# A change to a kernel

A Trainium2 kernel in raw Bass for eight cores. Each change is traced through the code before it is run; then its result is given, and at the end why.

## The inputs

From the reference program:

~~~python
kernel_name = 'mk_seq_preln_d1_jaxref_1024_80472a'
def setup_inputs(seed: int = 0):
    np.random.seed(seed)
    _w = jnp.asarray
    def _L0_attn_setup():
        import jax, jax.numpy as jnp
        import numpy as np
        B, S, D, H, DH, FF = (4, 4096, 1024, 16, 64, 4096)
        EPS = 1e-06
        def _layer_norm(x, g, b):
            m = jnp.mean(x, axis=-1, keepdims=True)
            v = jnp.mean(jnp.square(x - m), axis=-1, keepdims=True)
            return (x - m) * jax.lax.rsqrt(v + 1e-05) * g + b
        key = jax.random.key(seed)
        ks = jax.random.split(key, 8)
        s = 0.02
        return {'src': jax.random.normal(ks[0], (B, S, D), dtype=jnp.float32), 'Wq': jax.random.normal(ks[1], (D, H * DH), dtype=jnp.float32) * s, 'bq': jnp.zeros((H * DH,), jnp.float32), 'Wk': jax.random.normal(ks[2], (D, H * DH), dtype=jnp.float32) * s, 'bk': jnp.zeros((H * DH,), jnp.float32), 'Wv': jax.random.normal(ks[3], (D, H * DH), dtype=jnp.float32) * s, 'bv': jnp.zeros((H * DH,), jnp.float32), 'Wo': jax.random.normal(ks[4], (H * DH, D), dtype=jnp.float32) * s, 'bo': jnp.zeros((D,), jnp.float32), 'W1': jax.random.normal(ks[5], (D, FF), dtype=jnp.float32) * s, 'b1': jnp.zeros((FF,), jnp.float32), 'W2': jax.random.normal(ks[6], (FF, D), dtype=jnp.float32) * s, 'b2': jnp.zeros((D,), jnp.float32), 'g1': jnp.ones((D,), jnp.float32), 'be1': jnp.zeros((D,), jnp.float32), 'g2': jnp.ones((D,), jnp.float32), 'be2': jnp.zeros((D,), jnp.float32)}
    _L0_attn_in = _L0_attn_setup()
    def _L0_ffn_setup():
        import jax, jax.numpy as jnp
        import numpy as np
        R = 64
        key = jax.random.key(seed)
        k1, k2, k3 = jax.random.split(key, 3)
        B, S, D_IN, D_OUT = (8, 4096, 1024, 1024)
        x = jax.random.normal(k1, (B, S, D_IN), dtype=jnp.float32)
        weight = jax.random.normal(k2, (D_OUT, D_IN), dtype=jnp.float32) * (1.0 / np.sqrt(D_IN))
        disha = jax.random.normal(k3, (R, D_OUT), dtype=jnp.float32) * 0.01
        return {'x': x, 'weight': weight, 'disha': disha}
    _L0_ffn_in = _L0_ffn_setup()
    _d = {
        "L0_attn_src": _L0_attn_in["src"],
        "L0_attn_Wq": _L0_attn_in["Wq"],
        "L0_attn_bq": _L0_attn_in["bq"],
        "L0_attn_Wk": _L0_attn_in["Wk"],
        "L0_attn_bk": _L0_attn_in["bk"],
        "L0_attn_Wv": _L0_attn_in["Wv"],
        "L0_attn_bv": _L0_attn_in["bv"],
        "L0_attn_Wo": _L0_attn_in["Wo"],
        "L0_attn_bo": _L0_attn_in["bo"],
        "L0_attn_W1": _L0_attn_in["W1"],
        "L0_attn_b1": _L0_attn_in["b1"],
        "L0_attn_W2": _L0_attn_in["W2"],
        "L0_attn_b2": _L0_attn_in["b2"],
        "L0_attn_g1": _L0_attn_in["g1"],
        "L0_attn_be1": _L0_attn_in["be1"],
        "L0_attn_g2": _L0_attn_in["g2"],
        "L0_attn_be2": _L0_attn_in["be2"],
        "L0_ffn_weight": _L0_ffn_in["weight"],
        "L0_ffn_disha": _L0_ffn_in["disha"],
    }
    _x0 = _d["L0_attn_src"]
    _d["L0_attn_src"] = jax.random.normal(jax.random.fold_in(jax.random.key(seed), 1), (8, 4096, 1024), dtype=_x0.dtype)
    del _x0
    return _d
~~~

## The kernel

This version passes the check below. Parts that the changes do not touch are left out, as marked.

~~~python
import contextlib
import numpy as np
import ml_dtypes
import concourse.bass as bass
import concourse.mybir as mybir
from concourse.bass_utils import run_bass_kernel_spmd
F32 = mybir.dt.float32
BF16 = mybir.dt.bfloat16
U8 = mybir.dt.uint8
AF = mybir.ActivationFunctionType
ALU = mybir.AluOpType
S, D, P, T, H, DH, FF = 4096, 1024, 128, 32, 16, 64, 4096
NCH = D // P
NFCH = FF // P
NSUP = T // 2
LAG = 5
HALF = 512
EPS_LN = 1e-5
EPS_Z = 1e-6
BF = np.dtype(ml_dtypes.bfloat16)
def build_nc():
# ... lines 22 to 29 left out
    wf_d = nc.dram_tensor("WfT", [D, D], F32, kind="ExternalInput").ap()
    dsh_d = nc.dram_tensor("disha2", [P, D], F32, kind="ExternalInput").ap()
    bqb_d = nc.dram_tensor("bqr", [P, D], F32, kind="ExternalInput").ap()
    bvc_d = nc.dram_tensor("bvc", [P, NCH], F32, kind="ExternalInput").ap()
    b1_d = nc.dram_tensor("b1c", [P, NFCH], F32, kind="ExternalInput").ap()
    bkb_d = nc.dram_tensor("bkr", [P, D], F32, kind="ExternalInput").ap()
    bob_d = nc.dram_tensor("bor", [P, D], F32, kind="ExternalInput").ap()
    b2b_d = nc.dram_tensor("b2r", [P, D], F32, kind="ExternalInput").ap()
    g1_d = nc.dram_tensor("g1r", [P, D], F32, kind="ExternalInput").ap()
    be1_d = nc.dram_tensor("be1r", [P, D], F32, kind="ExternalInput").ap()
    g2_d = nc.dram_tensor("g2r", [P, D], F32, kind="ExternalInput").ap()
# ... lines 41 to 46 stand in the diff
    ARENA = 227072
    es = contextlib.ExitStack()
    with es:
        arena = es.enter_context(nc.sbuf_tensor("arena", [P, ARENA], U8))
        av = arena.ap()
        def VF(off, n):
            return av[:, off:off + 4 * n].bitcast(F32)
        def VB(off, n):
            return av[:, off:off + 2 * n].bitcast(BF16)
        def chunks(v):
            return v.rearrange("p (c s) -> p c s", c=NCH)
        w2_v = [VB(2048 * c, D) for c in range(NFCH)]
        REG = [65536 + 16384 * r for r in range(6)]
        w1_v = [chunks(VB(REG[j], NCH * D)) for j in range(4)]
        m_v = chunks(VB(REG[4], NCH * D))
        wf_v = chunks(VB(REG[5], NCH * D))
# ... lines 63 to 65 left out
        wo_v = chunks(VB(REG[2], NCH * D))
        W = 163840
        srcT = [chunks(VB(REG[3], NCH * 512)), chunks(VB(REG[3] + 8192, NCH * 512))]
# ... lines 69 to 71 left out
        xbst = VF(W + 16384, D)
        be2b = VF(W + 20480, D)
        kbf = [VB(W + 24576, D), VB(W + 26624, D)]
        vbf = [VB(W + 28672, D), VB(W + 30720, D)]
        srcbf = [VB(W + 32768, D), VB(W + 34816, D)]
# ... lines 77 to 82 stand in the diff
        eqs, eqj = VB(W + 53248, D), VB(W + 32768, D)
        xe = [VF(2048 * (16 + 2 * k), D) for k in range(6)]
        kx = [VB(2048 * 28, D), VB(2048 * 29, D)]
        zf1, ebf1 = VF(2048 * 14, D), VB(2048 * 30, D)
        slot = [VF(W + 4096 * k, D) for k in range(6)]
# ... lines 88 to 91 left out
        dsh2 = g2b
# ... lines 93 to 95 left out
        qT = [chunks(v) for v in qf]
        nT = chunks(VB(W + 55296, D))
        nTf = VF(W + 55296, HALF)
        pr0, pr0b, pr1 = VF(W + 16384, D), VF(W + 45056, D), VF(W + 40960, D)
        b2b = VB(W + 32768, D)
        ksr = VB(W + 59392, D)
        kvz = VB(W + 55296, D)
# ... lines 103 to 106 left out
        identb = VB(o, P)
        onesb = VB(o + 256, P)
        b1c = VF(o + 512, NFCH)
# ... lines 110 to 114 left out
        bvc = VF(o + 1088, NCH)
# ... lines 116 to 118 left out
        mvt = [VF(o + 1456 + 8 * k, 2) for k in range(2)]
        mvx = [VF(o + 1472 + 8 * k, 2) for k in range(2)]
        ru = [VF(o + 1488 + 4 * k, 1) for k in range(2)]
        rt = [VF(o + 1496 + 4 * k, 1) for k in range(2)]
# ... lines 123 to 126 left out
        psY = es.enter_context(nc.psum_tensor("psY", [P, 2048], F32))
        psH = es.enter_context(nc.psum_tensor("psH", [P, 1024], F32))
        psS = es.enter_context(nc.psum_tensor("psS", [P, 1024], F32))
        psK, psV = psY[:, 0:1024], psY[:, 1024:2048]
        ybank = [psY[:, 512 * k:512 * (k + 1)] for k in range(4)]
# ... lines 132 to 138 stand in the diff
        s_id, s_const, s_rows = sema("id_in"), sema("const_in"), sema("rows_in")
        s_wk = [sema("wk_in%d" % w) for w in range(NCH)]
# ... lines 141 to 144 left out
        s_x01, s_xeo, s_be2 = [sema("x0_out"), sema("x1_out")], sema("xe_out"), sema("be2_in")
        s_xbst = sema("xb_out")
        s_qst, s_qn = [sema("q_out0"), sema("q_out1")], [sema("q_in0"), sema("q_in1")]
        s_qt = [sema("qT0"), sema("qT1")]
# ... lines 149 to 155 stand in the diff
        a_mem, a_bn, a_var, a_ln, a_rstd = (sema("a_mem"), sema("a_bn"), sema("a_var"),
                                            sema("a_ln"), sema("a_rstd"))
        a_src, a_tr, a_ev, a_k, a_v, a_z = (sema("a_src"), sema("a_tr"), sema("a_ev"),
                                            sema("a_k"), sema("a_v"), sema("a_z"))
# ... lines 160 to 166 stand in the diff
            sema("f_nm"), sema("f_m"), sema("f_me"), sema("f_md"), sema("f_pr"), sema("f_mem"))
        b_h, b_g, b_y, b_yd = sema("b_h"), sema("b_g"), sema("b_y"), sema("b_yd")
        b_src, b_bo, b_at, b_t, b_bnt, b_mvt, b_rt = (sema("b_src"), sema("b_bo"), sema("b_at"),
                                                      sema("b_t"), sema("b_bnt"), sema("b_mvt"),
                                                      sema("b_rt"))
        b_gt, b_x1, b_x1b, b_b2, b_tx, b_xT = (sema("b_gt"), sema("b_x1"), sema("b_x1b"),
# ... lines 173 to 178 stand in the diff
            sema("b_bnx"), sema("b_mvx"), sema("b_rx"), sema("b_n"), sema("b_tn"), sema("b_nT"),
            sema("b_wf"), sema("b_o"))
        e_cen, e_tn, e_nT, s_oe = sema("e_cen"), sema("e_tn"), sema("e_nT"), sema("oe_out")
        b_ws, b_et, b_eu, b_ex = sema("b_ws"), sema("b_et"), sema("b_eu"), sema("b_ex")
# ... lines 183 to 188 left out
        def q_raw(j, sub):
            if j < 2:
                return slot[5].bitcast(BF16)[:, sub * D:(sub + 1) * D]
            return qf[1] if sub == 0 else home(j, 1).bitcast(BF16)[:, 0:D]
        def k_bank(t):
            return [psK, psV, psH.ap(), psK][t] if t < 4 else psK
        def v_bank(t):
# ... lines 196 to 201 stand in the diff
            return s_x[t if t < 8 else t % 2]
        def x_done(eng, t):
            eng.wait_ge(x_sem(t), 16 if t < 8 else 16 * (t // 2 - 2))
# ... lines 205 to 210 left out
        def k_free(eng, t, done):
            if t >= 6:
                eng.wait_ge(done, t - 1)
            elif t >= 4:
                eng.wait_ge(done, t - 3)
        def sync_a(sy):
# ... lines 217 to 230 left out
            def src_turn(t):
                g, lo = t // 4, (t % 4) * P
                sy.wait_ge(a_src, t + 1)
                if t >= 8:
                    sy.wait_ge(a_q, t - 7)
# ... lines 236 to 238 left out
            sy.dma_start(identb[:, :], idb_d).then_inc(s_id, 16)
# ... lines 240 to 246 left out
            sy.wait_ge(s_wv[NCH - 1], 16)
# ... lines 248 to 254 stand in the diff
            src_turn(6)
# ... lines 256 to 269 left out
        def pool_a(gp):
            def k_sum(t):
                gp.wait_ge(a_kb, t + 1)
                if t == 0:
                    gp.tensor_copy(kacc[:, :], kbf[0][:, :]).then_inc(a_ks, 1)
                else:
                    gp.wait_ge(a_ks, t)
                    gp.tensor_tensor(kacc[:, :], kacc[:, :], k_buf(t)[:, :],
                                     ALU.add).then_inc(a_ks, 1)
            def w2_load(c):
                gp.dma_start(w2_v[c][:, :], w2_d[c * P:(c + 1) * P, :]).then_inc(s_w2, 16)
# ... lines 281 to 286 stand in the diff
                    w = t - 8
                    gp.dma_start(wo_v[:, w, :], wo_d[w * P:(w + 1) * P, :]).then_inc(s_wo, 16)
                elif 16 <= t < 24:
# ... lines 290 to 300 left out
            gp.wait_ge(a_kb, 4)
# ... lines 302 to 306 left out
                    w_load(t)
# ... lines 308 to 319 stand in the diff
        def act_a(sc):
            def rstd(t):
                sc.wait_ge(a_var, t + 1)
                sc.activation(r0c[:, t:t + 1], r0c[:, t:t + 1], AF.Ln, bias=EPS_LN).then_inc(a_ln, 1)
                sc.wait_ge(a_ln, t + 1)
                sc.activation(r0c[:, t:t + 1], r0c[:, t:t + 1], AF.Exp,
                              scale=-0.5).then_inc(a_rstd, 1)
            def k_exp(t):
                sc.wait_ge(a_z, t + 1)
                if t >= 4:
                    sc.wait_ge(a_kb, t)
                elif t >= 2:
                    sc.wait_ge(a_kb, t - 1)
# ... lines 333 to 374 left out
            rstd(7)
# ... lines 376 to 381 stand in the diff
                    src_scaled(t + 3)
                q_store(sc, t - LAG)
        def q_in(v, t):
            v.wait_ge(a_q, t + 1)
            if t == 0:
                v.wait_ge(a_bq, 1)
            else:
                v.wait_ge(a_qt, t)
            v.tensor_tensor(zfq[:, :], psS[:, :], bq1b[:, :], ALU.add).then_inc(a_qz, 1)
        def q_out(v, t):
            v.wait_ge(a_qe, t + 1)
            if t >= 2:
# ... lines 394 to 401 stand in the diff
            v.scalar_tensor_tensor(nm0c[:, :], m0c[:, :], -1.0, r0c[:, :], ALU.mult,
                                   ALU.mult).then_inc(f_nm, 1)
            v.wait_ge(a_ks, T - 2)
# ... lines 405 to 408 left out
            v.tensor_tensor(kalo[:, :], kacc[:, :], kahi[:, :], ALU.subtract).then_inc(f_lo, 1)
        def dve_a(v):
# ... lines 411 to 490 left out
            v.tensor_scalar(bq1b[:, :], bq1b[:, :], 1.0, None, ALU.add).then_inc(a_bq, 1)
            for t in range(5, T):
# ... lines 493 to 497 left out
                elif t < T - 2:
                    x_be2(t + 2)
                k_out(t)
                q_in(v, t - LAG)
# ... lines 502 to 507 stand in the diff
            g, lo = t // 4, (t % 4) * P
# ... lines 509 to 520 stand in the diff
            q_half(te, t, 0)
            q_half(te, t, 1)
        def kv_sum(te, t):
            te.wait_ge(a_kb, t + 1)
            te.wait_ge(a_vb, t + 1)
            for c in range(NCH):
                ii = te.matmul(psH[:, c * P:(c + 1) * P], vbf[t % 2][:, c * P:(c + 1) * P],
                               k_buf(t)[:, c * P:(c + 1) * P],
                               start=(t == 0 and c in (0, 4)), stop=(t == T - 1 and c in (3, 7)))
            ii.then_inc(a_kv, 1)
# ... lines 531 to 617 left out
        def src_norm(sc, j, sub):
            t = 2 * j + sub
            sc.wait_ge(s_xs[sub], 16 * (j + 1))
            sc.activation(home(j, sub)[:, :], home(j, sub)[:, :], AF.Identity,
                          bias=nm0c[:, t:t + 1], scale=r0c[:, t:t + 1]).then_inc(b_src, 1)
        def bo_add(gp, j, sub):
            gp.wait_ge(b_src, 2 * j + sub + 1)
            gp.tensor_tensor(home(j, sub)[:, :], home(j, sub)[:, :], bob[:, :],
# ... lines 626 to 633 stand in the diff
            ii.then_inc(b_at, 1)
        def t_add(v, j, sub, nh, bank):
            half = home(j, sub)[:, nh * HALF:(nh + 1) * HALF]
            v.wait_ge(b_at, 4 * j + 2 * sub + nh + 1)
            v.wait_ge(b_bo, 2 * j + sub + 1)
            v.tensor_tensor(half, bank, half, ALU.add).then_inc(b_t, 1)
        def t_stats(v, j, sub):
# ... lines 641 to 645 left out
            v.bn_aggr(mvt[sub][:, :], bnst[sub][:, :, :]).then_inc(b_mvt, 1)
        def t_rstd(gp, j, sub):
            gp.wait_ge(b_mvt, 2 * j + sub + 1)
            gp.tensor_scalar(rt[sub][:, :], mvt[sub][:, 1:2], EPS_LN, None,
                             ALU.add).then_inc(b_et, 1)
            gp.wait_ge(b_et, 2 * j + sub + 1)
            gp.tensor_tensor(rt[sub][:, :], rt[sub][:, :], mhc[:, :], ALU.pow).then_inc(b_rt, 1)
        def x1(v, j, sub):
            n, hm = 2 * j + sub + 1, home(j, sub)
            v.wait_ge(b_mvt, n)
            v.scalar_tensor_tensor(hm[:, :], hm[:, :], mvt[sub][:, 0:1], g1b[:, :], ALU.subtract,
                                   ALU.mult).then_inc(b_gt, 1)
            v.wait_ge(b_gt, n)
            v.wait_ge(b_rt, n)
            v.scalar_tensor_tensor(hm[:, :], hm[:, :], rt[sub][:, 0:1], be1b[:, :], ALU.mult,
                                   ALU.add).then_inc(b_x1, 1)
# ... lines 662 to 671 left out
        def b2_add(gp, j, sub):
            gp.wait_ge(b_x1b, 2 * j + sub + 1)
            gp.wait_ge(b_x1, 2 * j + sub + 1)
            gp.tensor_tensor(home(j, sub)[:, :], home(j, sub)[:, :], b2b[:, :],
                             ALU.add).then_inc(b_b2, 1)
# ... lines 677 to 686 left out
        def x1_tr(te, j, sub, bank):
            te.wait_ge(b_x1b, 2 * j + sub + 1)
            for c in range(NCH):
                ii = te.transpose(bank[:, c * P:(c + 1) * P], nb[:, c * P:(c + 1) * P],
                                  identb[:, :])
            ii.then_inc(b_tx, 1)
        def x1_out(sc, j, sub, bank):
            sc.wait_ge(b_tx, 2 * j + sub + 1)
            if j == 1:
                sc.wait_ge(b_qh, 4)
            sc.activation(x1T[j % 2][:, :, sub * P:(sub + 1) * P], chunks(bank),
                          AF.Copy).then_inc(b_xT, 1)
        def q_load(sy, j, sub):
            sy.dma_start(q_raw(j, sub)[:, :], q_d[2 * j + sub]).then_inc(s_qn[sub], 16)
# ... lines 701 to 708 stand in the diff
        def q_scale(v, j, sub, done):
            n, q = 2 * j + sub + 1, q_raw(j, sub)
            v.wait_ge(b_den, done)
# ... lines 712 to 717 left out
            v.tensor_tensor(qh, qh, zb, ALU.mult).then_inc(b_qh, 1)
        def q_tile(v, j, sub):
            v.wait_ge(s_qn[sub], 16 * (j + 1))
            q = q_raw(j, sub)
            if j == 1:
                if sub == 1:
                    v.wait_ge(b_den, 3)
                else:
                    v.wait_ge(a_qt, T)
# ... lines 727 to 730 left out
            else:
# ... lines 732 to 738 stand in the diff
                    v.wait_ge(b_den, 4 + n)
                for h in range(2):
                    v.tensor_tensor(prod[h], q[:, h * HALF:(h + 1) * HALF],
                                    ksr[:, h * HALF:(h + 1) * HALF], ALU.mult).then_inc(b_pr, 1)
# ... lines 743 to 791 left out
        def n_norm(v, j, sub):
# ... lines 793 to 800 left out
            v.tensor_scalar(nb[:, :], home(j, sub)[:, :], mvx[sub][:, 0:1], rx[sub][:, 0:1],
                            ALU.subtract, ALU.mult).then_inc(b_n, 1)
        def final(te, j, sub, nh, bank):
            te.wait_ge(s_tn[sub], 16 * (j + 1))
            for c in range(NCH):
                ii = te.matmul(bank, nT[:, c, :], wf_v[:, c, nh * HALF:(nh + 1) * HALF],
                               start=(c == 0), stop=(c == NCH - 1))
            ii.then_inc(b_wf, 1)
        def o_add(v, j, sub, nh, bank):
            half = home(j, sub)[:, nh * HALF:(nh + 1) * HALF]
            v.wait_ge(b_wf, 4 * j + 2 * sub + nh + 1)
            v.tensor_tensor(half, bank, half, ALU.add).then_inc(b_o, 1)
        def o_store(sy, j, sub):
# ... lines 814 to 832 stand in the diff
            x_in(sy, 0, 0)
            x_in(sy, 0, 1)
            for sub in range(2):
                sy.wait_ge(s_qst[sub], 16)
                q_load(sy, 0, sub)
            sy.wait_ge(a_kv, T)
# ... lines 839 to 858 stand in the diff
            gp.dma_start(bob[:, :], bob_d).then_inc(s_bo, 16)
            gp.wait_ge(a_k, T)
            for w in range(NCH):
# ... lines 862 to 869 stand in the diff
            for sub in range(2):
# ... lines 871 to 913 stand in the diff
                x, y = r * DH, (r + 1) * DH
                bcol = bvc[x:y, :]
# ... lines 916 to 918 left out
            v.wait_ge(a_kv, T)
# ... lines 920 to 923 left out
                                ALU.add).then_inc(f_kvz, 1)
# ... lines 925 to 947 stand in the diff
            v.wait_ge(b_mvt, n)
            v.scalar_tensor_tensor(hm[:, :], hm[:, :], mvt[1][:, 0:1], g1b[:, :], ALU.subtract,
                                   ALU.mult).then_inc(b_gt, 1)
            v.wait_ge(b_gt, n)
            v.wait_ge(b_rt, n)
# ... lines 953 to 990 stand in the diff
                if part is kbf[1]:
                    te.wait_ge(a_kb, T)
                for nh in range(2):
                    ii = te.matmul(psK[:, nh * 512:(nh + 1) * 512], onesb[:, :],
                                   part[:, nh * 512:(nh + 1) * 512], start=(part is kahi),
                                   stop=(part is kbf[1]))
# ... lines 997 to 1036 stand in the diff
            else:
                sy.wait_ge(b_xa, 2 * i - 1)
# ... lines 1039 to 1044 left out
                if i + 2 < NSUP:
                    sy.wait_ge(b_at, 4 * (i + 2))
# ... lines 1047 to 1057 left out
            if i + 2 < NSUP:
                if i >= 1:
                    sy.wait_ge(s_out[0], 16 * i)
# ... lines 1061 to 1067 stand in the diff
                sy.wait_ge(s_out[1], 16 * (i - 1))
            xb_in(sy, i, 0)
# ... lines 1070 to 1114 stand in the diff
                x_rstd(gp, i - 1, 0)
                if i + 1 < NSUP:
                    t_rstd(gp, i + 1, 0)
# ... lines 1118 to 1126 left out
        EARLY = NFCH - len(hL)
# ... lines 1128 to 1130 left out
        def y_done(n):
            return n + 1 - (n + 1) // NFCH
        def act_b(sc, i):
            pre, post, far = i + 1 < NSUP, i >= 1, i + 2 < NSUP
            for c in range(NFCH):
# ... lines 1136 to 1142 stand in the diff
                    else:
                        sc.wait_ge(b_y, y_done(n - 3))
                sc.activation(h_buf(n)[:, :], hbank[n % 2], AF.Gelu,
                              bias=b1c[:, c:c + 1]).then_inc(b_g, 1)
                if c == 13 and pre and post:
# ... lines 1148 to 1155 stand in the diff
                    x1_out(sc, 1, 0, sbf[0])
                if c == (21 if post else 22) and pre:
                    x1_cast(sc, i + 1, 1)
                if c == 25 and not post:
# ... lines 1160 to 1162 left out
                if c == 3 and i == 1:
                    src_norm(sc, 2, 0)
        def dve_b(v, i):
            pre, post, far = i + 1 < NSUP, i >= 1, i + 2 < NSUP
            if post:
# ... lines 1168 to 1174 stand in the diff
            if pre and i != 1:
                t_add(v, i + 1, 0, 0, sbank[0])
                t_add(v, i + 1, 0, 1, sbank[1])
            if post:
# ... lines 1179 to 1208 left out
        def y_step(te, n):
            i, c = n // NFCH, n % NFCH
# ... lines 1211 to 1217 stand in the diff
                if c == 0 and i >= 1:
                    te.wait_ge(b_u, 4 * (i - 1) + k + 1)
                ii = te.matmul(ybank[k], h_buf(n)[:, (k // 2) * P:(k // 2 + 1) * P],
                               w2_v[c][:, (k % 2) * HALF:(k % 2 + 1) * HALF], start=(c == 0),
                               stop=(c == NFCH - 1))
                if c == NFCH - 1:
                    ii.then_inc(b_yd, 1)
            if c < NFCH - 1:
                ii.then_inc(b_y, 1)
        def pe_b(te, i):
            pre, post, far = i + 1 < NSUP, i >= 1, i + 2 < NSUP
            for c in range(NFCH):
# ... lines 1230 to 1239 left out
                for w in range(NCH):
                    ii = te.matmul(hbank[n % 2], w1_v[c // NCH][:, w, (c % NCH) * P:(c % NCH + 1) * P],
                                   x1T[i % 2][:, w, :], start=(w == 0), stop=(w == NCH - 1))
# ... lines 1243 to 1259 stand in the diff
                        te.wait_ge(b_t, 4 * (i + 1) + 1)
                    else:
                        te.wait_ge(b_o, 4 * (i - 2) + 3)
                    if i == 1:
                        te.wait_ge(b_ws, 16)
# ... lines 1265 to 1447 left out
def kernel(**inputs):
# ... lines 1449 to 1455 left out
    shared = {
# ... lines 1457 to 1460 left out
        "bqr": rows("L0_attn_bq"), "bvc": cols("L0_attn_bv", NCH),
        "b1c": cols("L0_attn_b1", NFCH),
        "bkr": rows("L0_attn_bk"), "bor": rows("L0_attn_bo"), "b2r": rows("L0_attn_b2"),
        "g1r": rows("L0_attn_g1"), "be1r": rows("L0_attn_be1"),
# ... lines 1465 to 1470 stand in the diff
    for b in range(B):
        m = dict(shared)
        m["x"] = np.ascontiguousarray(x[b])
# ... lines 1474 to 1477 left out
~~~

## The check

Each version is built for the chip and then run in the instruction-level simulator with its race detector on. The run must end, and the outputs must be finite and agree with the reference within bounds. A version can fail by a data race, a semaphore race, a deadlock, NaN or inf, wrong values, a read of memory that it has not written, or a refusal by the build. The simulator fills memory that was never written with NaN and refuses most reads of bytes that still belong to an earlier tile.

## Change 1, to the kernel above

~~~diff
--- before.py
+++ after.py
@@ -41,6 +41,7 @@
     be2_d = nc.dram_tensor("be2r", [P, D], F32, kind="ExternalInput").ap()
     idb_d = nc.dram_tensor("identb", [P, P], BF16, kind="ExternalInput").ap()
     one_d = nc.dram_tensor("onesb", [P, P], BF16, kind="ExternalInput").ap()
+    shr_d = nc.dram_tensor("shareb", [P, P], BF16, kind="ExternalInput").ap()
     out_d = nc.dram_tensor("out", [S, D], F32, kind="ExternalOutput").ap()
     q_d = nc.dram_tensor("q_s", [T, P, D], BF16, kind="Internal").ap()
     xb_d = nc.dram_tensor("xb_s", [T, P, D], F32, kind="Internal").ap()
@@ -77,6 +78,8 @@
         kahi, kalo = srcbf
         bq1b = VF(W + 36864, D)
         zfq = VF(W + 40960, D)
+        bqs, shareb = VB(2048 * 29, D), VB(W + 50688, P)
+        bqt = VF(2048 * 14, D)
         qn = [VB(2048 * 30, D), VB(2048 * 31, D)]
         bk1b = VF(W + 45056, D)
         ebf = VB(W + 51200, D)
@@ -132,7 +135,7 @@
         hbank = [psH[:, 0:256], psH[:, 512:768]]
         sbank = [psS[:, 0:512], psS[:, 512:1024]]
         sbf = [psS.ap().bitcast(BF16)[:, 1024 * k:1024 * (k + 1)] for k in range(2)]
-        ybf = [psY.ap().bitcast(BF16)[:, 1024 * k:1024 * (k + 1)] for k in range(4)]
+        hbf = [psH.ap().bitcast(BF16)[:, 1024 * k:1024 * (k + 1)] for k in range(2)]
         psT = sbf[1]
         def sema(name):
             return es.enter_context(nc.semaphore(name))
@@ -149,7 +152,7 @@
         s_bq, s_g1, s_g2, s_bo, s_b2 = (sema("bq_in"), sema("g1_in"), sema("g2_in"),
                                         sema("bo_in"), sema("b2_in"))
         s_xs, s_xb = [sema("xs_in0"), sema("xs_in1")], sema("xb_in")
-        s_wf, s_dsh = [sema("wf_in0"), sema("wf_in1")], sema("dsh_in")
+        s_wf, s_dsh = [sema("wf_in%d" % k) for k in range(3)], sema("dsh_in")
         s_out = [sema("out0"), sema("out1")]
         s_tr = [sema("srcT0"), sema("srcT1")]
         s_tx, s_tn = [sema("x1T0"), sema("x1T1")], [sema("nT0"), sema("nT1")]
@@ -160,7 +163,7 @@
         a_ke, a_kb, a_vb, a_kv, a_ks, a_xb = (sema("a_ke"), sema("a_kb"), sema("a_vb"),
                                               sema("a_kv"), sema("a_ks"), sema("a_xb"))
         a_q, a_qz, a_qe, a_qt = sema("a_q"), sema("a_qz"), sema("a_qe"), sema("a_qt")
-        a_bq, a_nmu, a_nma = sema("a_bq"), sema("a_nmu"), sema("a_nma")
+        a_bq, a_bs, a_nmu, a_nma = sema("a_bq"), sema("a_bs"), sema("a_nmu"), sema("a_nma")
         f_hi, f_lo, f_kr, f_kc, f_kv, f_kvz = (
             sema("f_hi"), sema("f_lo"), sema("f_kr"), sema("f_kc"), sema("f_kv"), sema("f_kvz"))
         f_nm, f_m, f_me, f_md, f_pr, f_mem = (
@@ -173,6 +176,7 @@
                                                sema("b_b2"), sema("b_tx"), sema("b_xT"))
         b_pr, b_den, b_de, b_rc, b_qh = (sema("b_pr"), sema("b_den"), sema("b_de"), sema("b_rc"),
                                          sema("b_qh"))
+        b_qtr, b_qT = sema("b_qtr"), sema("b_qT")
         b_u, b_bnu, b_mvu, b_ru, b_gu, b_xa = (sema("b_u"), sema("b_bnu"), sema("b_mvu"),
                                                sema("b_ru"), sema("b_gu"), sema("b_xa"))
         b_bnx, b_mvx, b_rx, b_n, b_tn, b_nT, b_wf, b_o = (
@@ -196,6 +200,10 @@
             return [psV, psH.ap(), psK, psV][t] if t < 4 else psV
         def eq(t):
             return eqj if t >= T - LAG else eqs
+        def q_bank(t):
+            return psV if t in (T - 4, T - 3, T - 1) else psS.ap()
+        def q_val(t):
+            return zfq if t < T - LAG else q_bank(t)
         def x_buf(t):
             return xe[t - 2] if 2 <= t < 8 else xbuf[t % 2]
         def x_sem(t):
@@ -248,7 +256,7 @@
             x_load(6)
             x_load(7)
             sy.dma_start(bq1b[:, :], bqb_d).then_inc(s_bq, 16)
-            for dst, src in [(onesb, one_d), (b1c, b1_d), (bvc, bvc_d)]:
+            for dst, src in [(onesb, one_d), (b1c, b1_d), (bvc, bvc_d), (shareb, shr_d)]:
                 sy.dma_start(dst[:, :], src).then_inc(s_rows, 16)
             x_keep(0)
             x_keep(1)
@@ -281,6 +289,7 @@
             def w_load(t):
                 if t == 20:
                     gp.wait_ge(s_xeo, 96)
+                    gp.wait_ge(a_bs, 5)
                 if t < 28:
                     w2_load(t - 6)
                 if 8 <= t < 16:
@@ -308,12 +317,15 @@
             w2_load(27)
             w2_load(28)
         def q_exp(sc, t):
-            sc.wait_ge(a_qz, t + 1)
+            if t < T - LAG:
+                sc.wait_ge(a_qz, t + 1)
+            else:
+                sc.wait_ge(a_q, t + 1)
             if t >= 1:
                 sc.wait_ge(a_qt, t)
             if t == T - LAG:
                 sc.wait_ge(f_kr, 1)
-            sc.activation(eq(t)[:, :], zfq[:, :], AF.Exp, bias=-1.0).then_inc(a_qe, 1)
+            sc.activation(eq(t)[:, :], q_val(t), AF.Exp, bias=-1.0).then_inc(a_qe, 1)
         def q_store(eng, t):
             eng.wait_ge(a_qt, t + 1)
             eng.dma_start(q_d[t], qn[t % 2][:, :]).then_inc(s_qst[t % 2], 16)
@@ -376,6 +388,10 @@
             for t in range(5, T):
                 k_exp(t)
                 q_exp(sc, t - LAG)
+                if t == T - 1:
+                    sc.wait_ge(f_nm, 1)
+                    src_norm(sc, 0, 0)
+                    src_norm(sc, 0, 1)
                 v_out(t)
                 if t + 3 < T:
                     rstd(t + 3)
@@ -394,8 +410,28 @@
                 v.wait_ge(s_qst[t % 2], 16 * (t // 2))
             elif t == 0:
                 v.wait_ge(a_kb, 4)
-            v.scalar_tensor_tensor(qn[t % 2][:, :], eq(t)[:, :], 1.0, zfq[:, :], ALU.min,
+            v.scalar_tensor_tensor(qn[t % 2][:, :], eq(t)[:, :], 1.0, q_val(t), ALU.min,
                                    ALU.max).then_inc(a_qt, 1)
+        def bq_split(v, k):
+            if k == 0:
+                v.wait_ge(a_bq, 1)
+                v.wait_ge(a_kv, 4)
+                v.wait_ge(a_ks, 4)
+                ii = v.tensor_copy(bqs[:, :], bq1b[:, :])
+            elif k == 1:
+                v.wait_ge(a_bs, 1)
+                ii = v.tensor_tensor(bqt[:, :], bq1b[:, :], bqs[:, :], ALU.subtract)
+            elif k == 2:
+                v.wait_ge(a_bs, 2)
+                v.tensor_copy(bqs[32:64, :], bqt[32:64, :])
+                ii = v.tensor_copy(bqs[64:128, :], bqt[64:128, :])
+            elif k == 3:
+                v.wait_ge(a_bs, 3)
+                ii = v.tensor_tensor(bqt[64:128, :], bqt[64:128, :], bqs[64:128, :], ALU.subtract)
+            else:
+                v.wait_ge(a_bs, 4)
+                ii = v.tensor_copy(bqs[64:128, :], bqt[64:128, :])
+            ii.then_inc(a_bs, 1)
         def last_prep(v):
             v.memset(kvz[:, :], 0.0).then_inc(f_mem, 1)
             v.wait_ge(a_rstd, T)
@@ -502,6 +538,8 @@
                 if t + 3 < T:
                     stats(t + 3)
                 q_out(v, t - LAG)
+                if 8 <= t < 13:
+                    bq_split(v, t - 8)
                 if t == T - 2:
                     last_prep(v)
         def q_half(te, t, nh):
@@ -509,12 +547,25 @@
             if t == 0 and nh == 0:
                 te.wait_ge(s_wq, 16 * NCH)
                 te.wait_ge(a_ev, 6)
-            elif nh == 0:
+            elif t <= T - LAG and nh == 0:
                 te.wait_ge(a_qz, t)
+            elif t == T - 4 and nh == 0:
+                te.wait_ge(a_vb, T)
+            elif t == T - 2 and nh == 0:
+                te.wait_ge(b_qT, 2)
+            elif t > T - 4 and nh == 0:
+                te.wait_ge(a_qt, T - 3 if t == T - 3 else T - 2)
+            late = t >= T - LAG
+            if t == T - LAG and nh == 0:
+                te.wait_ge(a_bs, 5)
+            bank = q_bank(t)[:, nh * HALF:(nh + 1) * HALF]
             for w in range(NCH):
-                ii = te.matmul(sbank[nh], srcT[g % 2][:, w, lo:lo + P],
+                ii = te.matmul(bank, srcT[g % 2][:, w, lo:lo + P],
                                wq_v[:, w, nh * HALF:(nh + 1) * HALF], start=(w == 0),
-                               stop=(w == NCH - 1))
+                               stop=(w == NCH - 1 and not late))
+            if late:
+                ii = te.matmul(bank, shareb[:, :], bqs[:, nh * HALF:(nh + 1) * HALF], start=False,
+                               stop=True)
             if nh == 1:
                 ii.then_inc(a_q, 1)
         def q_proj(te, t):
@@ -626,8 +677,10 @@
                              ALU.add).then_inc(b_bo, 1)
         def attn(te, j, sub, nh, bank):
             for c in range(NCH):
-                if c == 0 and nh == 0:
-                    te.wait_ge(s_qt[sub], 16 * (j + 1))
+                if c == 0 and nh == 0 and j < 2:
+                    te.wait_ge(b_qT, 2 * j + sub + 1)
+                elif c == 0 and nh == 0:
+                    te.wait_ge(s_qt[sub], 16 * (j - 1))
                 ii = te.matmul(bank, qT[sub][:, c, :],
                                m_v[:, c, nh * HALF:(nh + 1) * HALF], start=(c == 0),
                                stop=(c == NCH - 1))
@@ -701,8 +754,21 @@
         def q_turn(sy, j, sub):
             sy.wait_ge(b_qh, 2 * j + sub + 1)
             if sub == 1:
-                sy.wait_ge(s_qt[0], 16 * (j + 1))
+                sy.wait_ge(s_qt[0], 16 * (j - 1))
             sy.dma_start_transpose(qT[sub][:, :, :], q_raw(j, sub)[:, :]).then_inc(s_qt[sub], 16)
+        def q_tr(te, j, sub):
+            te.wait_ge(b_qh, 2 * j + sub + 1)
+            if sub == 0:
+                te.wait_ge(a_qt, T - 4 if j == 0 else T - 1)
+            for c in range(NCH):
+                ii = te.transpose(sbf[sub][:, c * P:(c + 1) * P],
+                                  q_raw(j, sub)[:, c * P:(c + 1) * P], identb[:, :])
+            ii.then_inc(b_qtr, 1)
+        def q_tr_out(sc, j, sub):
+            sc.wait_ge(b_qtr, 2 * j + sub + 1)
+            if j == 1:
+                sc.wait_ge(b_at, 2 * sub + 2)
+            sc.activation(qT[sub][:, :, :], chunks(sbf[sub]), AF.Copy).then_inc(b_qT, 1)
         def q_den(v, j, sub, k, n, prod):
             v.tensor_reduce(zh[sub][:, k:k + n], prod.rearrange("p (h d) -> p h d", d=DH),
                             mybir.AxisListType.X, ALU.add).then_inc(b_den, 1)
@@ -732,7 +798,8 @@
                 n = 4 * (j - 2) + 2 * sub
                 prod = [home(j, 1)[:, HALF:D], nTf]
                 if j == 2:
-                    v.wait_ge(s_qt[1], 32)
+                    v.wait_ge(b_qtr, 4)
+                    v.wait_ge(b_ws, 15)
                 else:
                     v.wait_ge(s_out[1], 16 * (j - 2))
                 if sub == 1:
@@ -814,19 +881,19 @@
             t = 2 * j + sub
             sy.wait_ge(b_o, 2 * t + 2)
             sy.dma_start(out_d[t * P:(t + 1) * P, :], home(j, sub)[:, :]).then_inc(s_out[sub], 16)
-        mbank = [psH[:, 0:512], psH[:, 512:1024], ybank[0], ybank[1]]
-        zring = [slot[4][:, 0:HALF], slot[4][:, HALF:D]]
-        M_DVE = [5, 7, 9, 11]
-        M_ACT = [j for j in range(2 * NCH) if j not in M_DVE]
-        def m_done(eng, j):
-            if j in M_ACT:
-                eng.wait_ge(f_me, M_ACT.index(j) + 1)
+        mpair = [psH.ap(), psK]
+        zring = [slot[4][:, 0:HALF], slot[4][:, HALF:D], nTf]
+        M_DVE = [5, 7]
+        M_ACT = [c for c in range(NCH) if c not in M_DVE]
+        def m_done(eng, c):
+            if c in M_ACT:
+                eng.wait_ge(f_me, M_ACT.index(c) + 1)
             else:
-                eng.wait_ge(f_md, M_DVE.index(j) + 1)
+                eng.wait_ge(f_md, M_DVE.index(c) + 1)
         def wf_in(sy, h):
             c, lo = h // 2, HALF * (h % 2)
-            sy.dma_start(zring[h % 2], wf_d[c * P:(c + 1) * P, lo:lo + HALF]
-                         ).then_inc(s_wf[h % 2], 16)
+            sy.dma_start(zring[h % 3], wf_d[c * P:(c + 1) * P, lo:lo + HALF]
+                         ).then_inc(s_wf[h % 3], 16)
         def sync_f(sy):
             sy.wait_ge(a_src, T)
             sy.wait_ge(a_xb, T)
@@ -839,20 +906,24 @@
             sy.wait_ge(f_kr, 1)
             sy.dma_start(g1b[:, :], g1_d).then_inc(s_g1, 16)
             sy.dma_start(be1b[:, :], be1_d).then_inc(s_g1, 16)
+            sy.wait_ge(a_qz, T - LAG)
+            sy.wait_ge(a_bs, 5)
+            sy.dma_start(dsh2[:, :], dsh_d).then_inc(s_dsh, 16)
             sy.wait_ge(f_kvz, 2)
             sy.wait_ge(b_src, 2)
             x_in(sy, 1, 0)
             x_in(sy, 1, 1)
-            q_turn(sy, 0, 0)
+            sy.wait_ge(b_den, 1)
             for h in range(2):
                 wf_in(sy, h)
             q_store(sy, T - 5)
-            q_turn(sy, 0, 1)
+            sy.wait_ge(b_qtr, 1)
             q_load(sy, 1, 0)
+            sy.wait_ge(b_qtr, 2)
+            q_load(sy, 1, 1)
             q_store(sy, T - 4)
-            sy.wait_ge(s_qt[1], 16)
-            q_load(sy, 1, 1)
-            q_store(sy, T - 3)
+            sy.wait_ge(f_m, NCH)
+            wf_in(sy, 2)
             sy.wait_ge(s_xbst, 16 * (T - 8))
             sy.wait_ge(s_xeo, 96)
         def pool_f(gp):
@@ -862,8 +933,8 @@
                 gp.dma_start(w1_v[1][:, w, :],
                              w1_d[w * P:(w + 1) * P, D:2 * D]).then_inc(s_w1[1], 16)
             gp.wait_ge(s_bo, 16)
-            gp.wait_ge(a_kb, T)
             bo_add(gp, 0, 0)
+            bo_add(gp, 0, 1)
             gp.wait_ge(f_kc, 1)
             gp.wait_ge(s_xbst, 16 * (T - 8))
             gp.wait_ge(a_z, T)
@@ -871,43 +942,46 @@
                 gp.wait_ge(s_qn[sub], 16)
                 gp.tensor_tensor((pr0, pr0b)[sub][:, :], q_raw(0, sub)[:, :], ksr[:, :],
                                  ALU.mult).then_inc(f_pr, 1)
-            bo_add(gp, 0, 1)
-            gp.wait_ge(f_m, 16)
+            gp.wait_ge(f_m, NCH)
             for w in range(NCH):
                 gp.dma_start(w1_v[2][:, w, :],
                              w1_d[w * P:(w + 1) * P, 2 * D:3 * D]).then_inc(s_w1[2], 16)
-            t_rstd(gp, 0, 0)
-            t_rstd(gp, 0, 1)
         def act_f(sc):
-            def m_out(j):
-                c, nh = j // 2, j % 2
-                sc.wait_ge(f_m, j + 1)
-                sc.activation(m_v[:, c, nh * HALF:(nh + 1) * HALF], mbank[j % 4],
-                              AF.Copy).then_inc(f_me, 1)
-            sc.wait_ge(f_nm, 1)
-            src_norm(sc, 0, 0)
-            src_norm(sc, 0, 1)
+            def m_out(c):
+                sc.wait_ge(f_m, c + 1)
+                sc.activation(m_v[:, c, :], mpair[c % 2], AF.Copy).then_inc(f_me, 1)
+            def rstd_0(sub):
+                n = sub + 1
+                sc.wait_ge(b_mvt, n)
+                sc.activation(rt[sub][:, :], mvt[sub][:, 1:2], AF.Ln, bias=EPS_LN).then_inc(b_et, 1)
+                sc.wait_ge(b_et, n)
+                sc.activation(rt[sub][:, :], rt[sub][:, :], AF.Exp, scale=-0.5).then_inc(b_rt, 1)
             sc.wait_ge(f_kr, 1)
             sc.activation(ksr[:, :], psK, AF.Copy).then_inc(f_kc, 1)
-            for j in (0, 1, 2, 3, 4, 6):
-                m_out(j)
             q_exp(sc, T - 5)
-            for j in (8, 10, 12, 13, 14, 15):
-                m_out(j)
+            for c in range(4):
+                m_out(c)
             q_exp(sc, T - 4)
+            q_tr_out(sc, 0, 0)
+            m_out(4)
+            m_out(6)
+            q_tr_out(sc, 0, 1)
             src_norm(sc, 1, 0)
+            rstd_0(0)
             q_exp(sc, T - 3)
+            rstd_0(1)
             x1_cast(sc, 0, 0)
-            x1_out(sc, 0, 0, ybf[2])
-            x1_out(sc, 0, 1, ybf[3])
+            x1_out(sc, 0, 0, hbf[0])
+            q_store(sc, T - 3)
             q_exp(sc, T - 2)
+            x1_out(sc, 0, 1, hbf[1])
+            q_exp(sc, T - 1)
         def dve_f(v):
-            def m_out(j):
-                c, nh = j // 2, j % 2
-                v.wait_ge(f_m, j + 1)
-                v.tensor_copy(m_v[:, c, nh * HALF:(nh + 1) * HALF], mbank[j % 4]).then_inc(f_md, 1)
+            def m_out(c):
+                v.wait_ge(f_m, c + 1)
+                v.tensor_copy(m_v[:, c, :], mpair[c % 2]).then_inc(f_md, 1)
             kvp, kzp, ztmp, ksp = chunks(psH), chunks(kvz), chunks(zf), chunks(psK)
-            v.wait_ge(s_rows, 48)
+            v.wait_ge(s_rows, 64)
             v.wait_ge(f_kc, 1)
             v.wait_ge(a_kb, T)
             for r in range(2):
@@ -925,23 +999,20 @@
             v.wait_ge(f_pr, 1)
             q_den(v, 0, 0, 0, H, pr0)
             q_scale(v, 0, 0, 1)
-            q_in(v, T - 5)
-            for j in M_DVE:
-                m_out(j)
+            q_out(v, T - 5)
             v.wait_ge(f_pr, 2)
             q_den(v, 0, 1, 0, H, pr0b)
             q_scale(v, 0, 1, 2)
-            q_out(v, T - 5)
-            q_in(v, T - 4)
+            m_out(5)
+            q_out(v, T - 4)
+            m_out(7)
             v.wait_ge(s_g1, 32)
-            t_add(v, 0, 0, 0, mbank[0])
-            t_add(v, 0, 0, 1, mbank[1])
+            t_add(v, 0, 0, 0, psH[:, 0:HALF])
+            t_add(v, 0, 0, 1, psH[:, HALF:D])
             t_stats(v, 0, 0)
-            q_out(v, T - 4)
-            q_in(v, T - 3)
-            x1(v, 0, 0)
             t_add(v, 0, 1, 0, ybank[0])
             t_add(v, 0, 1, 1, ybank[1])
+            x1(v, 0, 0)
             t_stats(v, 0, 1)
             q_out(v, T - 3)
             hm, n = home(0, 1), 2
@@ -953,38 +1024,36 @@
             v.wait_ge(b_tx, 1)
             v.scalar_tensor_tensor(nb[:, :], hm[:, :], rt[1][:, 0:1], be1b[:, :], ALU.mult,
                                    ALU.add).then_inc(b_x1b, 1)
-            q_in(v, T - 2)
+            q_out(v, T - 2)
             v.scalar_tensor_tensor(hm[:, :], hm[:, :], rt[1][:, 0:1], be1b[:, :], ALU.mult,
                                    ALU.add).then_inc(b_x1, 1)
-            q_out(v, T - 2)
         def pe_f(te):
-            def m_proj(j):
-                c, nh = j // 2, j % 2
-                if j == 0:
+            def m_proj(c):
+                if c == 0:
                     te.wait_ge(f_kvz, 2)
                     te.wait_ge(s_wo, 16 * NCH)
-                elif j >= 4:
-                    m_done(te, j - 4)
-                elif j == 2:
+                elif c >= 2:
+                    m_done(te, c - 2)
+                else:
                     te.wait_ge(f_kc, 1)
-                te.matmul(mbank[j % 4], kvz[:, c * P:(c + 1) * P],
-                          wo_v[:, c, nh * HALF:(nh + 1) * HALF], start=True,
-                          stop=True).then_inc(f_m, 1)
-            def m_group(k):
-                for j in range(4 * k, 4 * k + 4):
-                    m_proj(j)
+                for nh in range(2):
+                    ii = te.matmul(mpair[c % 2][:, nh * HALF:(nh + 1) * HALF],
+                                   kvz[:, c * P:(c + 1) * P],
+                                   wo_v[:, c, nh * HALF:(nh + 1) * HALF], start=True, stop=True)
+                ii.then_inc(f_m, 1)
             def attn_00(nh):
+                if nh == 0:
+                    te.wait_ge(b_qT, 1)
+                    m_done(te, NCH - 2)
+                    m_done(te, NCH - 1)
                 for c in range(NCH):
-                    if c == 0:
-                        m_done(te, 12 + nh)
-                        te.wait_ge(s_qt[0], 16)
-                    m_done(te, 2 * c + nh)
-                    ii = te.matmul(mbank[nh], qT[0][:, c, :], m_v[:, c, nh * HALF:(nh + 1) * HALF],
+                    ii = te.matmul(psH[:, nh * HALF:(nh + 1) * HALF], qT[0][:, c, :],
+                                   m_v[:, c, nh * HALF:(nh + 1) * HALF],
                                    start=(c == 0), stop=(c == NCH - 1))
                 ii.then_inc(b_at, 1)
             sums = (kahi, kalo, kbf[0], kbf[1])
             te.wait_ge(f_lo, 1)
-            te.wait_ge(s_rows, 48)
+            te.wait_ge(s_rows, 64)
             te.wait_ge(a_z, T)
             te.wait_ge(a_kb, T - 1)
             for part in sums:
@@ -997,40 +1066,44 @@
             ii.then_inc(f_kr, 1)
             kv_sum(te, T - 1)
             q_proj(te, T - 5)
-            m_group(0)
-            m_group(1)
+            m_proj(0)
+            m_proj(1)
             q_half(te, T - 4, 0)
-            m_group(2)
+            m_proj(2)
+            m_proj(3)
             q_half(te, T - 4, 1)
-            m_group(3)
+            q_tr(te, 0, 0)
+            m_proj(4)
+            m_proj(5)
+            m_proj(6)
+            q_tr(te, 0, 1)
+            m_proj(7)
             attn_00(0)
             attn_00(1)
-            q_proj(te, T - 3)
-            m_done(te, 14)
-            m_done(te, 15)
             attn(te, 0, 1, 0, ybank[0])
             attn(te, 0, 1, 1, ybank[1])
-            q_proj(te, T - 2)
-            x1_tr(te, 0, 0, ybf[2])
-            x1_tr(te, 0, 1, ybf[3])
+            q_proj(te, T - 3)
+            q_half(te, T - 2, 0)
+            x1_tr(te, 0, 0, hbf[0])
+            q_half(te, T - 2, 1)
+            q_half(te, T - 1, 0)
+            x1_tr(te, 0, 1, hbf[1])
+            q_half(te, T - 1, 1)
         def sync_b(sy, i):
             if i == 0:
-                q_store(sy, T - 2)
-                sy.wait_ge(a_qz, T)
-                sy.dma_start(dsh2[:, :], dsh_d).then_inc(s_dsh, 16)
-                q_store(sy, T - 1)
-                for h in range(2, 16):
-                    sy.wait_ge(b_ws, h - 1)
+                for h in range(3, 16):
+                    sy.wait_ge(b_ws, h - 2)
                     wf_in(sy, h)
-                    if h in (3, 4):
-                        q_turn(sy, 1, h - 3)
-                    elif h == 7:
+                    if h == 4:
+                        q_store(sy, T - 2)
+                    elif h == 5:
+                        q_store(sy, T - 1)
+                    elif h == 10:
                         sy.wait_ge(b_at, 8)
                         q_load(sy, 2, 0)
-                        sy.wait_ge(s_qt[1], 32)
                         q_load(sy, 2, 1)
-                    elif h in (12, 13):
-                        q_turn(sy, 2, h - 12)
+                for sub in range(2):
+                    q_turn(sy, 2, sub)
                 sy.wait_ge(b_ws, 16)
                 x_in(sy, 2, 0)
                 sy.dma_start(g2b[:, :], g2_d).then_inc(s_g2, 16)
@@ -1061,7 +1134,7 @@
                     x_in(sy, i + 2, 0)
                     q_turn(sy, i + 2, 0)
                     q_turn(sy, i + 2, 1)
-                sy.wait_ge(s_qt[1], 16 * (i + 3))
+                sy.wait_ge(s_qt[1], 16 * (i + 1))
             elif i + 1 < NSUP:
                 sy.wait_ge(s_out[1], 16 * i)
             else:
@@ -1070,45 +1143,46 @@
         def pool_b(gp, i):
             def w_sum(h):
                 c, lo = h // 2, HALF * (h % 2)
-                gp.wait_ge(s_wf[h % 2], 16 * (h // 2 + 1))
+                gp.wait_ge(s_wf[h % 3], 16 * (h // 3 + 1))
                 if h == 0:
                     gp.wait_ge(s_dsh, 16)
-                gp.tensor_tensor(wf_v[:, c, lo:lo + HALF], zring[h % 2], dsh2[:, lo:lo + HALF],
+                gp.tensor_tensor(wf_v[:, c, lo:lo + HALF], zring[h % 3], dsh2[:, lo:lo + HALF],
                                  ALU.add).then_inc(b_ws, 1)
             if i == 0:
                 bo_add(gp, 1, 0)
-                for h in range(8):
+                for h in range(16):
                     w_sum(h)
-                    if h == 0:
+                    if h == 2:
                         gp.wait_ge(a_q, T)
-                    elif h == 4:
-                        for k in range(2):
-                            gp.wait_ge(s_qst[k], 16 * (T // 2))
-                    if h < 4:
-                        for w in (2 * h, 2 * h + 1):
+                    if 2 <= h < 6:
+                        for w in (2 * h - 4, 2 * h - 3):
                             gp.dma_start(w1_v[3][:, w, :],
                                          w1_d[w * P:(w + 1) * P, 3 * D:4 * D]
                                          ).then_inc(s_w1[3], 16)
-                    elif h < 7:
-                        c = NFCH - 7 + h
+                    if h == 3:
+                        bo_add(gp, 1, 1)
+                        gp.wait_ge(a_qt, T)
+                        gp.dma_start(b2b[:, :], b2b_d).then_inc(s_b2, 16)
+                    elif h == 6:
+                        for k in range(2):
+                            gp.wait_ge(s_qst[k], 16 * (T // 2))
+                        gp.wait_ge(s_b2, 16)
+                        b2_add(gp, 0, 0)
+                    elif h == 7:
+                        b2_add(gp, 0, 1)
+                    elif h == 9:
+                        t_rstd(gp, 1, 0)
+                    elif h == 11:
+                        t_rstd(gp, 1, 1)
+                    elif h == 13:
+                        b2_add(gp, 1, 0)
+                    elif h == 15:
+                        b2_add(gp, 1, 1)
+                    if 6 <= h < 9:
+                        c = NFCH - 9 + h
                         gp.dma_start(w2_v[c][:, :],
                                      w2_d[c * P:(c + 1) * P, :]).then_inc(s_w2b, 16)
-                    if h == 1:
-                        bo_add(gp, 1, 1)
-                    elif h == 4:
-                        t_rstd(gp, 1, 0)
-                    elif h == 6:
-                        t_rstd(gp, 1, 1)
-                gp.wait_ge(a_qt, T)
-                gp.dma_start(b2b[:, :], b2b_d).then_inc(s_b2, 16)
-                for h in range(8, 16):
-                    w_sum(h)
-                gp.wait_ge(s_b2, 16)
-                b2_add(gp, 0, 0)
-                b2_add(gp, 0, 1)
                 bo_add(gp, 2, 0)
-                b2_add(gp, 1, 0)
-                b2_add(gp, 1, 1)
             else:
                 u_rstd(gp, i - 1, 0)
                 u_rstd(gp, i - 1, 1)
@@ -1136,7 +1210,7 @@
                 n = NFCH * i + c
                 sc.wait_ge(b_h, n + 1)
                 if n == 0:
-                    sc.wait_ge(s_rows, 48)
+                    sc.wait_ge(s_rows, 64)
                 if n >= 3 and n < NFCH * LAST + EARLY:
                     if c == 2:
                         sc.wait_ge(b_yd, 4 * i)
@@ -1148,8 +1222,8 @@
                     src_norm(sc, i + 1, 1)
                 if c == 3 and not post:
                     src_norm(sc, 1, 1)
-                if c == 4 and not post:
-                    q_exp(sc, T - 1)
+                if c in (9, 10) and not post:
+                    q_tr_out(sc, 1, c - 9)
                 if c == (16 if post else 18) and pre:
                     x1_cast(sc, i + 1, 0)
                 if c == 20 and not post:
@@ -1168,7 +1242,6 @@
                 for k in range(4):
                     u_add(v, i - 1, k)
             else:
-                q_in(v, T - 1)
                 q_out(v, T - 1)
                 q_tile(v, 1, 0)
                 q_tile(v, 1, 1)
@@ -1211,7 +1284,7 @@
             te.wait_ge(b_g, n + 1)
             if n == 0:
                 te.wait_ge(s_w2, 16 * (NFCH - 3))
-                te.wait_ge(a_vb, T)
+                te.wait_ge(a_qt, T)
             if n == NFCH - 3:
                 te.wait_ge(s_w2b, 48)
             for k in range(2 if n >= NFCH * LAST + EARLY else 4):
@@ -1243,17 +1316,17 @@
                 ii.then_inc(b_h, 1)
                 if n >= 1:
                     y_step(te, n - 1)
-                if c == 1 and not post:
-                    q_proj(te, T - 1)
+                if c in (8, 9) and not post:
+                    q_tr(te, 1, c - 8)
                 if c == (0 if post else 13) and pre:
                     if i >= 2:
                         te.wait_ge(b_o, 4 * (i - 2) + 3)
-                    elif i == 0:
-                        te.wait_ge(a_qz, T)
                     attn(te, i + 1, 0, 0, sbank[0])
                 if c == (1 if post else 14) and pre:
                     if i >= 2:
                         te.wait_ge(b_o, 4 * (i - 2) + 4)
+                    elif i == 0:
+                        te.wait_ge(b_qT, 4)
                     attn(te, i + 1, 0, 1, sbank[1])
                 if c == 12 and post:
                     if pre:
@@ -1465,6 +1538,7 @@
         "g2r": rows("L0_attn_g2"), "be2r": rows("L0_attn_be2"),
         "identb": np.eye(P, dtype=np.float32).astype(BF),
         "onesb": np.ones((P, P), dtype=np.float32).astype(BF),
+        "shareb": np.repeat([1 / 32, 1 / 64], P // 2)[:, None].repeat(P, 1).astype(BF),
     }
     nc = build_nc()
     in_maps = []
~~~

### Trace

**Step 1. Hunks in order.**
- A new input `shareb` [128,128] bf16. New views: `bqs` = bytes 59392–61440 (the `kx[1]` bytes), `bqt` = 28672–32768 (the `zf1` bytes), `shareb` = W+50688, 256 bytes.
- `ybf` becomes `hbf` (psH banks). `s_wf` gets three entries. `a_bs`, `b_qtr` and `b_qT` are added.
- `q_bank`/`q_val`: tiles 27 and 30 use psS; tiles 28, 29 and 31 use psV. From tile 27 on, `q_exp`/`q_out` read PSUM directly.
- `s_rows` rises from 48 to 64. Pool waits `a_bs` 5 at t=20.
- `src_norm(0,*)` moves into `act_a`. `bq_split` runs at t=8..12. `q_half` gains a ninth matmul.
- For j<2, `q_turn` becomes `q_tr` (PE) and `q_tr_out` (ACT). `s_qt` counts drop by 32.
- `m_proj` works on bank pairs. The `zring` has three slots, the third being `nTf`.
- `rstd_0` on ACT replaces `t_rstd(0,*)`. `sync_b`, `pool_b`, `pe_f` and `pe_b` are reordered.

**Step 2. Does the bias matmul add exactly bq+1?** `shareb` rows 0–63 hold 1/32 and rows 64–127 hold 1/64. `bqs` gets the bf16 head on all rows at k=0. At k=2, rows 32–63 and 64–127 take the remainder. At k=3 and k=4, rows 64–127 take the second remainder. The sums are 32/32 of the head, 32/32 of the first remainder and 64/64 of the second. Both powers of two are exact in bf16. The slices start at partitions 32 and 64, and each two-input subtract has both inputs in one quadrant. Every row of `bqs` is written before `te.wait_ge(a_bs, 5)`. At k=2 the first copy has no increment; the second follows it on the Vector FIFO. The values are right.

**Step 3. Are the `bqs` and `bqt` bytes free?** `v.wait_ge(a_kv, 4)` and `v.wait_ge(a_ks, 4)` cover both readers of the first four k tiles. `zf1` shares its early use with `ebf1`, whose end is marked by `q_out(0)`'s `a_kb` 4, already passed on this engine. Chunks 14 and 15 of w2 load from t=20, after `gp.wait_ge(a_bs, 5)`; Vector reaches that at t=12. Chunk 29 loads at h=6 (`NFCH - 9 + h` = 29), after all q stores, so after the last bias matmul. Later users are closed off by these waits.

**Step 4. `shareb` at W+50688.** `bk1b` and `pr0b` end at W+49152, and `ebf` starts at W+51200. Whatever lies between is in left-out lines. The 1536 bytes below the view equal three 512-byte h buffers, which fits `b_y, y_done(n - 3)`, but this is not shown. The DMA is counted: four loads give 64, and PE waits 64 before tile 27.

**Step 5. PSUM for the last five q tiles.**
- Tile 27, psS: waits `a_qz` 27, so `q_in(26)` has read.
- Tile 28, psV: waits `a_vb` 32.
- Tile 29: waits `a_qt` 29, so tile 28 is consumed.
- Tile 30, psS: waits `b_qT` 2; `q_tr(0,0)` itself waited `a_qt` 28.
- Tile 31, psV: waits `a_qt` 30.
- `y_step(0)` waits `a_qt` 32 before writing psV. `q_tr(1,0)` waits `a_qt` 31 before psS.

`q_out` reads one PSUM tensor plus `eq` in SBUF, which is legal; the Trainium skill's PSUM page forbids only a second PSUM tensor input on VectorE. ACT and Vector do not read together, since `q_out` waits `a_qe`.

**Step 6. Does `m_proj` with `attn_00` conflict or stall?** The pairs are psH and psK. Chunk 0 waits `f_kvz` 2, chunk 1 waits `f_kc`, and chunk c waits `m_done(c-2)`. `M_ACT` is [0,1,2,3,4,6] and `M_DVE` is [5,7].
- PE: 0, 1, q28 half 0, 2, 3, q28 half 1, `q_tr(0,0)`, 4, 5, 6, `q_tr(0,1)`, 7.
- ACT: q27, m0–m3, q28, `q_tr_out(0,0)`, m4, m6, `q_tr_out(0,1)`.
- Vector: scale 0, q27, scale 1, m5, q28, m7.

PE chunk 6 needs ACT m4, which follows `q_tr_out(0,0)`, already fed. Chunk 7 needs Vector m5, whose `f_m` 6 is met. `attn_00` then waits chunks 6 and 7. No cycle.

**Step 7. The tail of `pe_f`/`act_f`/`dve_f`.** `rstd_0(0)` needs `b_mvt` 1 from `t_stats(0,0)`; `x1(0,0)` on Vector needs `b_rt` 1; `t_stats(0,1)` follows. ACT's `q_exp(29)` lies between and needs PE, whose tile 29 needs `a_qt` 29. `x1_tr(0,0)` needs `b_x1b` 1, and Vector's second `nb` write waits `b_tx` 1. Tile 31 half 1 follows `x1_tr(0,1)`, whose `b_x1b` 2 comes before Vector's `q_out(30)`. All progress. `hbf` banks were read by `t_add(0,0,*)` before `b_x1b` 1.

The `b_et`/`b_rt` increments now come from ACT and then Pool. Pool's third waits `b_mvt` 3, which Vector reaches after `v.wait_ge(b_rt, n)` with n=2, so they are ordered. `s_qst[1]` has tiles 27 (SP), 29 (ACT), 31 (SP); `q_out` waits each previous one.

**Step 8. Can moving `src_norm(0,*)` before `v_out(31)` lock ACT?** It needs `f_nm` (Vector at t=30) and `x_in(0,*)`, which SP issues after `a_src` 32 and `a_xb` 32. ACT scales source 31 at t=28. The `a_xb` increments are left out; `x_be2(t + 2)` under `t < T - 2` ends at t=29. No return edge to `v_out(31)` is visible.

**Step 9. Three-slot ring.** `wf_in(2)` overwrites `kvz` after `f_m` 8. For h≥3 the wait is `b_ws` h−2, the slot's previous reader. `s_wf[h % 3]` expects 16·(h//3+1), right for h=0, 3 and 15. `q_tile(2)` writes `nTf` after `b_ws` 15, and h=14 is that slot's last. Loads 0 and 1 wait `b_den` 1, covering `pr0`. `dsh2` waits both `a_qz` 27 and `a_bs` 5.

**Step 10. Phase-B cycles.** SP at h=10 waits `b_at` 8. Pool gets through h=9, including `t_rstd(1,0)`, without load 10, so ACT's cast at c=18 is fed. Pool at h=13 waits `b_x1` 3, while Vector's `q_tile(2,0)` waits `b_ws` 15. A deadlock follows if that q tile precedes `x1(1,0)` on Vector; those lines are left out. The q load itself waits `b_at` 8, so a late place is likely.

**Step 11. q transposes for j=1 and the counts after.** `q_tr_out(1,sub)` waits `b_at` 2 or 4, the readers of `qT[sub]`. `attn(1,0,0)` waits `b_qT` 3 and the second bank waits 4, so the psS evacuations are covered. `q_load(1,*)` waits `b_qtr` 1 and 2. For j=2, `s_qt` is 16·(j−1) = 16, and SP's `16 * (i + 1)` matches j=i+2. Pool's dropped `a_kb` 32 wait guarded no visible operand of `bo_add(0,0)`; `pr0b` over `bk1b` still has `a_z` 32.

**Step 12. Weighing.** No printed line yields a fault. The riskiest new access is the late q tiles in psV beside the y banks, closed by `te.wait_ge(a_qt, T)` in `y_step`. Residual risk lies in the hidden Vector order around `q_tile(2,0)` (a deadlock) and in the bytes at W+50688. The forecast is that the version passes.

Verdict before the run: it passes the check (chance of passing: 75 in 100).

### Result

The version failed with a data race.

~~~text
RaceCondition: Single-core race (core 0)
READ(arena) without proper synchronization with prior op WRITE(arena) which is Pool instruction #126, but this READ is only synchronized with Pool instructions through #116.
Prior Instruction I-1021 :  PL TensorTensor out=[dt.bfloat16@arena_set+73728:[[113536, 128], [1, 512]]] in=[dt.float32@arena_set+45056:[[56768, 128], [1, 512]], dt.float32@arena_set+50176:[[56768, 128], [1, 512]]] op=AluOpType.add  update:S[b_ws]++1
Current Instruction I-8733 :  PE Matmult out=[dt.float32@psY_set+1024:[[2048, 128], [1, 512]]] in=[dt.bfloat16@arena_set+73728:[[113536, 128], [1, 512]], dt.bfloat16@arena_set+61568:[[113536, 128], [1, 128]]] start_tensor_calc=True stop_tensor_calc=False tile_size=(128, 128) tile_position=(0, 0) 
~~~

## Trying a fix

The message sets a Pool write against a PE read. Offset 73728 counts bf16 elements, so it is byte 147456, `REG[5]`: `w_sum(0)` writes `wf_v[:, 0, 0:512]` there, from `zring[0]` and `dsh2`. The PE read has output element 1024 of psY (psV) and stationary byte 123136, which is `srcT[1][:, 0, 128:256]`: tile 29, half 0. Its moving operand at 73728 is therefore `wq_v`, on the same bytes. Before the change, `dsh2` loaded only after `a_qz` T, and the `s_dsh` wait in `w_sum(0)` carried that order. The change issues that load after `a_qz` T - LAG, while Pool meets `a_q` T only after `w_sum(2)`. Every sum overwrites part of `wq_v`, so `w_sum(0)`, `w_sum(1)` and `w_sum(2)` all have the slip. Waiting for `a_q` T ahead of the loop covers them and the later `w1_v[3]` loads, and keeps the early `dsh2` load.

~~~diff
--- before.py
+++ after.py
@@ -1151,8 +1151,7 @@
             if i == 0:
                 bo_add(gp, 1, 0)
+                gp.wait_ge(a_q, T)
                 for h in range(16):
                     w_sum(h)
-                    if h == 2:
-                        gp.wait_ge(a_q, T)
                     if 2 <= h < 6:
                         for w in (2 * h - 4, 2 * h - 3):
~~~

`a_q` reaches 32 with the second half of tile 31, after the last read of `wq_v`, so no sum can precede one. PE gets there without any `b_ws` count: SP stores tile 28 and ACT stores tile 29 before SP's first `b_ws` wait, and `rstd_0` runs on ACT. No new cycle shows. The remaining risks are the left-out Vector order around `q_tile(2,0)`, the bytes near `shareb`, and another fault hidden by this early stop. Chance of passing: 73 in 100.

The patched version passed the check.

The run confirms that the race is gone, and the check found no further fault; the patched version was not run on a chip. The patch cures the fault. It gives up the overlap of the first three sums with the last q projections, which was the fault itself, and keeps the early `dsh2` load. The wait could as well stand in `w_sum` under `if h == 0:`. "ACT stores tile 29 before SP's first `b_ws` wait" is false: nothing printed orders the two, and that store simply needs no `b_ws` count.

## Why change 1 failed

An operand may be overwritten only after its last reader. The rule comes from the code and the message. Before the change Pool's `gp.wait_ge(s_dsh, 16)` supplied that order through the load's gate; the later gate covers the bytes of `dsh2` but not the output of the sums. A chip is exposed too: the Trainium skill's overview page says that engines synchronize only through semaphores, so tiles 29 to 31 may multiply by sums of `WfT` and `disha2` in place of `Wq` (not run).

The trace in hindsight. Step 9 went wrong. It closed "`dsh2` waits both `a_qz` 27 and `a_bs` 5" for the bytes that the load writes, and never asked what the removed `sy.wait_ge(a_qz, T)` also guarded. The output `wf_v[:, c, lo:lo + HALF]` was not checked.

The printed code forces the location of `wq_v` almost by elimination. `w1_v[1]` loads after `a_k` T, `REG[2]` holds `wo_v`, `REG[3]` holds `srcT`, and `m_v` is written before tile 29. The old `pe_b` read `w1_v[0]` before `q_proj(te, T - 1)`. Only `REG[5]` remains among the six. The wait inside `if h == 2:` plainly follows three writes there.

Step 12's "No printed line yields a fault" is therefore false, and the psV reuse that it named as the riskiest access was not the one that raced. Step 10's possible deadlock around `q_tile(2,0)` did not occur: the patched version keeps those lines and passed.

To carry over. When a load's gate is loosened, list everything downstream that the old gate ordered, including the output bytes of the instruction that waits for the load, and check each against the last reader of the buffer sharing those bytes.
